# A change to a kernel

A Trainium2 kernel in raw Bass for eight cores. Each change is traced through the code before it is run; then its result is given, and at the end why.

## The inputs

From the reference program:

~~~python
kernel_name = 'mk_rec_standalone_d1_rec_r8_442ca6'
~~~

The reference program's inputs, by name, type and shape, before any split over the cores:

~~~text
r_input_ids: int32 [2048, 64]
L0_rec_item_emb: float32 [25001, 64]
L0_rec_pos_emb: float32 [64, 64]
L0_rec_ln1_g: float32 [2, 64]
L0_rec_ln1_b: float32 [2, 64]
L0_rec_Wq: float32 [2, 64, 64]
L0_rec_bq: float32 [2, 64]
L0_rec_Wk: float32 [2, 64, 64]
L0_rec_bk: float32 [2, 64]
L0_rec_Wv: float32 [2, 64, 64]
L0_rec_bv: float32 [2, 64]
L0_rec_ln2_g: float32 [2, 64]
L0_rec_ln2_b: float32 [2, 64]
L0_rec_W1: float32 [2, 64, 64]
L0_rec_b1: float32 [2, 64]
L0_rec_W2: float32 [2, 64, 64]
L0_rec_b2: float32 [2, 64]
L0_rec_lnf_g: float32 [64]
L0_rec_lnf_b: float32 [64]
L0_rec_out_item_emb: float32 [25000, 64]
~~~

## The kernel

This version passes the check below. Parts that the changes do not touch are left out, as marked.

~~~python
from contextlib import ExitStack
import concourse.bass as bass
from concourse import mybir
F32 = mybir.dt.float32
BF16 = mybir.dt.bfloat16
I32 = mybir.dt.int32
ALU = mybir.AluOpType
ACT = mybir.ActivationFunctionType
AX = mybir.AxisListType.X
P = 128
CORES = 8
LANES = 4
WIDE = 2
TILES = 8
PAIRS = TILES // 2
EPS = 1e-3
SEED = float(0x5F3759DF + 0xCB0000)
MASKED = -(2.0 ** 100)
class Steps:
    def __init__(self, sem, names):
        self.sem = sem
        self.per_pass = len(names)
        self.index = {name: i + 1 for i, name in enumerate(names)}
        assert len(self.index) == len(names)
    def at(self, n, *name):
        return n * self.per_pass + self.index[name]
    def start(self, n):
        return n * self.per_pass
def each(*names):
    return [(name, v) for name in names for v in range(WIDE)]
CHAIN = ("sum", "diff", "m2", "spread", "var64", "seed", "half", "times", "newton", "e1", "e2", "poly", "rstd")
def norm_steps(k):
    return [(name + k,) for name in CHAIN]
def recommender(nc, ids, item_emb, pos_emb, wqT, wkT, wv, w1, w2, cols, rows, out_emb, const, out):
    B, S = ids.shape
    NI, D = item_emb.shape
    NO = out_emb.shape[0]
    MASK_ID = NI - 1
    assert S == 64 and D == 64 and B % P == 0
    BATCH = 16 * LANES
    PASSES = B // BATCH
    T = B * S // P
    GROUPS = B // P
    TQ = T // P if T >= P else 1
    TR = min(T, P)
    HALF = NO // 2
    NSL = 500
    SLICES = NO // NSL
    STORES = GROUPS * SLICES // 2
    SBUFS = 7
    PG = P // BATCH
    SEQS = LANES * PASSES
    PER = 1
    LAG = 4
    RAWS = 4
    EL = 4
    PIECE = 4 * EL
    CHUNK = P * PIECE
    RAW_LOADS = -(-NO // CHUNK)
    ROUNDS = [(k, e) for k in range(RAW_LOADS) for e in range(2) if e == 0 or (k + 1) * CHUNK <= NO]
    assert HALF % NSL == 0 and (NO % CHUNK) % (2 * EL) == 0 and (NO % CHUNK) // (2 * EL) <= P
    ctx = ExitStack()
    with ctx:
        def sem(name):
            return ctx.enter_context(nc.semaphore(name))
        hid = ctx.enter_context(nc.sbuf_tensor("s_hid", [P, B], F32))
        embT = ctx.enter_context(nc.sbuf_tensor("s_embT", [P, HALF], F32))
        outs_all = ctx.enter_context(nc.sbuf_tensor("s_outs", [P, SBUFS * 2 * NSL], F32))
# ... lines 69 to 71 left out
        def sb(name, shape, dt=F32):
            return ph1.enter_context(nc.sbuf_tensor("s_" + name, shape, dt))
        ident = sb("ident", [P, P])
# ... lines 75 to 82 left out
        bd = {k: sb("bd_" + k, [P, P]) for k in ("m", "w1", "w2", "w1b", "w2b")}
        bdv = sb("bdv", [P, P])
        bdg = sb("bdg", [P, 2])
# ... lines 86 to 88 left out
        LT = sb("LT", [P, LANES, 32])
# ... lines 90 to 94 left out
        bv3 = sb("bv3", [P, PAIRS * P], BF16)
# ... lines 96 to 98 left out
        last_i = sb("last_i", [P, PASSES], I32)
        last_all = sb("last_all", [P, PASSES])
        LN = range(LANES)
        GR = range(LANES // WIDE)
        work = sb("work", [P, 14, 512])
        def slot(i):
            return work[:, i, :]
        def tiles(i):
            return work[:, i, :].rearrange("p (t f) -> p t f", f=D)
        tokens = sb("tokens", [P, SEQS, TILES, D])
        def SEQ(n, u):
            return tokens[:, n * LANES + u]
        G = [slot(v) for v in range(WIDE)]
        XN = [tiles(i) for i in (2, 3, 10, 11)]
        KT = [slot(i) for i in (4, 5, 8, 9)]
        QT = [slot(i) for i in (6, 7, 12, 13)]
        BLK = [sb(f"BLK{v}", [P, TILES, P]) for v in range(WIDE)]
        VG = sb("VG", [P, LANES, PAIRS, P])
        RES = [VG[:, u].rearrange("p x f -> p (x f)") for u in LN]
        S2 = sb("S2", [P, 2 * LANES, 512])
        S2T = [S2[:, u, :] for u in LN]
        S2Nb = sb("S2Nb", [P, WIDE, 512])
        def S2N(u, n):
            spare = u < WIDE and n % 2
            return (S2Nb[:, u, :] if spare else S2[:, LANES + u, :]).rearrange("p (t f) -> p t f", f=D)
# ... lines 124 to 132 left out
        GP = PG * D
# ... lines 134 to 141 left out
        st = {k: sb("st_" + k, [P, LANES, TILES]) for k in
              ("max", "den", "rden", "rq", "qs", "qsr", "qtok", "qrow")}
        kflag = [sb(f"kflag{g}", [P, LANES, 32]) for g in GR]
        kflagT = [sb(f"kflagT{g}", [P, P], BF16) for g in GR]
        XLM = sb("XLM", [P, D])
# ... lines 147 to 155 left out
        G2B = sb("G2B", [P, LANES, 32])
# ... lines 157 to 160 left out
        P2T = sb("P2T", [P, PAIRS, P])
        A2 = sb("A2", [P, D])
        X2a = rhat
        X2 = ph1.enter_context(nc.sbuf_tensor("s_X2", [P, PASSES, D], F32))
        pl = [ph1.enter_context(nc.psum_tensor(f"pl{u}", [P, 512], F32)) for u in LN]
        pr = ph1.enter_context(nc.psum_tensor("pr", [P, 512], F32))
        pm = ph1.enter_context(nc.psum_tensor("pm", [P, 512], F32))
        po = [ph1.enter_context(nc.psum_tensor(f"po{i}", [P, 512], F32)) for i in range(2)]
        AT_Q, AT_XL, AT_T, AT_G = P, P + WIDE * TILES, 2 * P, 3 * P
# ... lines 170 to 193 left out
        dve_g = [sem(f"dve_g{g}") for g in GR]
        act_g = [sem(f"act_g{g}") for g in GR]
        pe_g = [sem(f"pe_g{g}") for g in GR]
        dve_row = sem("dve_row")
        act_row = sem("act_row")
        pe_row = sem("pe_row")
        dve_steps = (each("cen1", "hat1") + [("qs",), ("qsr",), ("qtok",)] + [("qrow", k) for k in range(4)]
                     + [(name, v) for v in range(WIDE) for name in ("max", "shift")]
                     + [(name, v) for v in range(WIDE) for name in ("den", "rden", "rq", "prob")]
                     + each("res1", "bn2") + each("cen2", "hat2", "seq2") + [("last", 0), ("last", 1)])
        act_steps = (each("keyT", "qT") + [("kflagT",)] + each("g")
                     + each("v", "exp") + [(h, v) for v in range(WIDE) for h in ("pA", "pB")] + each("yT", "hT", "s2N"))
        pe_steps = each("keyT", "hatT") + [("kflagT",)] + each("g", "v") + [("qs",)] + each("s", "pT", "pv", "xtok", "yT", "h", "o", "s2N")
        DZ = [Steps(dve_z[g], norm_steps("") + [("kflag",)]) for g in GR]
        DY = [Steps(dve_y[g], norm_steps("")) for g in GR]
        DL = [Steps(dve_g[g], dve_steps) for g in GR]
        AL = [Steps(act_g[g], act_steps) for g in GR]
        PL = [Steps(pe_g[g], pe_steps) for g in GR]
        DR = Steps(dve_row, [("now",), ("kept",), ("xlm",), ("abn",)] + norm_steps("_a")
# ... lines 213 to 215 left out
        AR = Steps(act_row, [("qT",), ("exp",), ("a2T",)])
        PR = Steps(pe_row, [("xl",), ("qT",), ("g2",), ("s2",), ("flag",), ("p2T",), ("a2",), ("a2T",), ("o2",)])
# ... lines 218 to 222 left out
        DE = Steps(dve_end, end_steps)
        AE = Steps(act_end, [("yT",), ("hT",), ("fin",)])
        PE = Steps(pe_end, [("yT",), ("h",), ("o",), ("z",), ("fin",)])
# ... lines 226 to 229 left out
        LAST = PASSES - 1
        EARLY = 2 * 19
# ... lines 232 to 235 left out
            home.append((b, used[b]))
        ids_tiles = ids.rearrange("b s -> (b s)").rearrange("(q r p) -> r q p", r=TR, p=P)
        ids_rows = ids.rearrange("b s -> (b s)").rearrange("(c x a p) -> c a x p", x=PAIRS, a=2, p=P)
        ids_last = ids.rearrange("(n u t s) j -> u s t n j", u=LANES, t=TILES, s=2)
        def bc(ap, w=D):
            return ap.unsqueeze(2).broadcast_to([ap.shape[0], ap.shape[1], w])
        zeros = [bd["m"], bd["w1"], bd["w2"], bdv, bdg, bd["w1b"], bd["w2b"], last_i, G2B, bv3, BLK[0], BLK[1], P2T,
                 kflag[0], kflag[1], LT, X2]
        CLEARED = len(zeros) + 1
        CLEARED_ALL = CLEARED + 2 * LANES
        LOADS = 20 + 2 * LANES
        CW = [("ident", ident), ("maskid", maskid), ("later", later), ("ksel", ksel), ("rsel", rsel), ("other", other),
              ("abrow", abrow), ("ab01", ab01)]
        SET_ACT = 5
        SET_IDX, SET_KEPT = 8, 9
        SET_DVE = SET_KEPT + 2 + 3 + 7 + 3 + 2
        FILL_FIRST = 4
        def setup_sp(sp):
            sp.dma_start(ids_in[0:TR], ids_tiles[:, 0], allow_slow_non_contiguous=True).then_inc(ids_loaded, 16)
            sp.dma_start(fill_row[:], item_emb[NI - 1:NI].broadcast_to([P, D])).then_inc(fill_in, 16)
            sp.dma_start(pos[0:S, :], pos_emb).then_inc(pos_in[0], 16)
# ... lines 257 to 267 left out
            for dst, src in plain[:2]:
                sp.dma_start(dst, src, allow_slow_non_contiguous=True).then_inc(loaded, 16)
            for dst, src in plain[2:]:
                sp.dma_start(dst, src, allow_slow_non_contiguous=True).then_inc(loaded, 16)
            sp.wait_ge(cleared, CLEARED)
            for dst, src in into:
# ... lines 274 to 279 left out
        def emb_parts(load):
            left_over = NO - load * CHUNK
            return (P, PIECE) if left_over >= CHUNK else (left_over // (2 * EL), 2 * EL)
        def load_raw(act, load):
            n, items = emb_parts(load)
            if load >= RAWS:
                act.wait_ge(turned, ROUNDS.index((load - RAWS, 1)) + 1)
            act.dma_start(raw[load % RAWS][0:n, 0:items, :].rearrange("p a f -> p (a f)"),
                          out_emb[load * CHUNK:load * CHUNK + n * items].rearrange("(p a) f -> p (a f)", a=items)).then_inc(raw_in[load % RAWS], 16)
        def table_pe(pe, rounds):
            for r in rounds:
                load, e = ROUNDS[r]
                n, items = emb_parts(load)
                pe.wait_ge(raw_in[load % RAWS], 16 * (load // RAWS + 1))
                if r >= len(po):
                    pe.wait_ge(emb_put, r - len(po) + 1)
                for a in range(EL):
                    at = 2 * EL * e + 2 * a
                    m = nc.tensor.transpose(po[r % 2][:, a * P:a * P + n],
                                            raw[load % RAWS][0:n, at:at + 2, :].rearrange("p a f -> p (a f)"), ident[0:n, 0:n])
                m.then_inc(turned, 1)
        def table_act(act, rounds):
            for r in rounds:
                load, e = ROUNDS[r]
                n, items = emb_parts(load)
                at = load * CHUNK // 2
                act.wait_ge(turned, r + 1)
                nc.scalar.activation(embT[:, at:at + n * items // 2].rearrange("q (p a) -> q p a", a=items // 2)[:, :, EL * e:EL * e + EL],
                                     po[r % 2][:, :].rearrange("q (a p) -> q p a", a=EL)[:, 0:n, :], ACT.Copy).then_inc(emb_put, 1)
                if e == 1 and load + RAWS < RAW_LOADS:
                    load_raw(act, load + RAWS)
        def setup_act(act):
            act.dma_start(ident[:], const[:, 0:P]).then_inc(ident_in, 16)
            act.dma_start(cstage[:, 0:const.shape[1]], const[:, :]).then_inc(const_in, 16)
            act.wait_ge(set_pe, 2 + 4)
            nc.scalar.activation(bd["m"][0:D, 0:D], pr[0:D, 0:D], ACT.Copy, scale=0.125).then_inc(set_act, 1)
            nc.scalar.activation(bd["m"][D:P, D:P], pr[D:P, 0:D], ACT.Copy, scale=0.125).then_inc(set_act, 1)
            nc.scalar.activation(m2dup[:, 0:D], pr[0:D, 64:128], ACT.Copy, scale=0.125).then_inc(set_act, 1)
            nc.scalar.activation(m2dup[:, D:P], pr[0:D, 64:128], ACT.Copy, scale=0.125).then_inc(set_act, 1)
            nc.scalar.activation(cbias[:, :], pr[:, 128:130], ACT.Copy, scale=0.125).then_inc(set_act, 1)
        def setup_pool(pool):
            for t in zeros:
                nc.gpsimd.memset(t[:], 0).then_inc(cleared, 1)
            nc.gpsimd.memset(ones_b[:], 1.0).then_inc(cleared, 1)
            pool.wait_ge(cleared, CLEARED)
            for ab in range(2):
                for u in LN:
                    nc.gpsimd.memset(G2B[ab * D:ab * D + D, u, 16 + ab:17 + ab], 1.0).then_inc(cleared, 1)
            pool.wait_ge(cleared, CLEARED_ALL)
            pool.wait_ge(set_dve, SET_KEPT)
            for h in range(2):
                pool.wait_ge(pos_in[h], 16)
        def setup_pe(pe):
            pe.wait_ge(set_dve, 7)
            pe.wait_ge(ident_in, 16)
            nc.tensor.transpose(pl[0][:, 0:TR], idf[0:TR], ident[0:TR, 0:TR]).then_inc(set_pe, 1)
            nc.tensor.transpose(pl[1][:, 0:TR], idn[0:TR], ident[0:TR, 0:TR]).then_inc(set_pe, 1)
            pe.wait_ge(loaded, 16 * LOADS)
            nc.tensor.matmul(pr[:, 0:D], wq_d[:, 0, :], wk_s[:, 0, 0:D], start=True, stop=True).then_inc(set_pe, 1)
            nc.tensor.matmul(pr[0:D, D:P], wq_d[:, 1, 0:D], wk_s[:, 1, 0:D], start=True, stop=True).then_inc(set_pe, 1)
            for l in range(2):
                nc.tensor.matmul(pr[:, P + l:P + l + 1], wk_s[:, l, :], col[0:D, 5 + l:6 + l], start=True, stop=True).then_inc(set_pe, 1)
# ... lines 342 to 345 left out
            def done(ins):
                ins.then_inc(set_dve, 1)
                k[0] += 1
                dve.wait_ge(set_dve, k[0])
# ... lines 350 to 358 left out
            def fill(q):
                nc.vector.tensor_copy(tokens[:, q], fill_row[:].unsqueeze(1).broadcast_to([P, TILES, D])).then_inc(filled, 1)
# ... lines 361 to 368 left out
            def constants():
                dve.wait_ge(const_in, 16)
                at = 0
                for name, tile in CW:
                    if name != "ident":
                        nc.vector.tensor_copy(tile[:], cstage[:, at:at + tile.shape[1]]).then_inc(const_set, 1)
                    at += tile.shape[1]
# ... lines 376 to 417 left out
        def all_set(engine):
            engine.wait_ge(loaded, 16 * LOADS)
            engine.wait_ge(cleared, CLEARED_ALL)
            engine.wait_ge(set_act, SET_ACT)
            engine.wait_ge(const_set, len(CW) - 1)
            engine.wait_ge(set_dve, SET_DVE)
            engine.wait_ge(idflag_made, 1)
        def sequence_made(engine, n, u):
            engine.wait_ge(seq_made, (n * LANES + u + 1) * (TILES // PER))
        def flat(tile, lo=0, hi=512):
            return tile.rearrange("p t f -> p (t f)")[:, lo:hi] if len(tile.shape) == 3 else tile[:, lo:hi]
        def turn(bank, tile, pairs=PAIRS):
            for x in range(pairs):
                m = nc.tensor.transpose(bank[:, x * P:(x + 1) * P], flat(tile, x * P, (x + 1) * P), ident[:])
            return m
        def end_pe(pe, c, step):
            if step == "yT":
                pe.wait_ge(dve_end, DE.at(c, "hatb"))
                m = nc.tensor.transpose(pm[:, 0:GP], cenE.rearrange("p t f -> p (t f)"), ident[:])
            elif step == "h":
                pe.wait_ge(act_end, AE.at(c, "yT"))
                m = nc.tensor.matmul(pm[:, 0:GP], bd["w1b"][:], yTE, start=True, stop=True)
            elif step == "o":
                pe.wait_ge(act_end, AE.at(c, "hT"))
                m = nc.tensor.matmul(pm[:, 0:GP], bd["w2b"][:], hTE, start=True, stop=True)
            elif step == "z":
                pe.wait_ge(dve_end, DE.at(c, "z"))
                m = nc.tensor.transpose(pm[:, 0:GP], zE, ident[:])
            else:
                pe.wait_ge(dve_end, DE.at(c, "hatc"))
                for i in range(PG):
                    m = nc.tensor.transpose(pm[:, i * P:(i + 1) * P], hatE[:, i, :], ident[:])
            m.then_inc(pe_end, 1)
        def end_act(act, c, step):
            act.wait_ge(pe_end, PE.at(c, {"hT": "h"}.get(step, step)))
            if step == "yT":
                m = nc.scalar.activation(yTE, pm[:, 0:GP], ACT.Identity, scale=col[:, 9:10], bias=col[:, 10:11])
            elif step == "hT":
                m = nc.scalar.activation(hTE, pm[:, 0:GP], ACT.Relu, bias=col[:, 7:8])
            else:
                m = nc.scalar.activation(finE, pm[:, 0:PG * P], ACT.Identity, scale=col[:, 12:13], bias=col[:, 13:14])
            m.then_inc(act_end, 1)
# ... lines 460 to 477 left out
        def end_dve(dve, c, step):
            if step == "b":
                if c == 0:
                    dve.wait_ge(pe_g[0], PL[0].at(LAST, "s2N", WIDE - 1))
                dve.wait_ge(dve_row, DR.at(PG * c + PG - 1, "x2"))
                end_norm(dve, c, "b", X2[:, PG * c:PG * c + PG, :])
            elif step == "z":
                dve.wait_ge(pe_end, PE.at(c, "o"))
                nc.vector.scalar_tensor_tensor(out=zE, in0=pm[:, 0:GP], scalar=col[:, 11:12], in1=yTE,
                                               op0=ALU.add, op1=ALU.add).then_inc(dve_end, 1)
            elif step == "c":
                dve.wait_ge(pe_end, PE.at(c, "z"))
                nc.vector.tensor_tensor(zmE, pm[:, 0:GP].rearrange("p (t f) -> p t f", f=D),
                                        bc(last_all[:, PG * c:PG * c + PG]), ALU.mult).then_inc(dve_end, 1)
                dve.wait_ge(dve_end, DE.at(c, "zm"))
                end_norm(dve, c, "c", zmE)
            else:
                dve.wait_ge(act_end, AE.at(c, "fin"))
                for i in range(PG):
                    n = c * PG + i
                    m = nc.vector.tensor_copy(hid[:, n * BATCH:(n + 1) * BATCH].rearrange("p (u t s) -> p u s t", u=LANES, s=2),
                                              finE[:, i * P:(i + 1) * P].rearrange("p (u s t) -> p u s t", u=LANES, t=TILES)[:, :, 0:2, :])
                m.then_inc(dve_end, 1)
        def multiply(pe, group):
            for k in group:
                c, j, half = k // SLICES, k % SLICES // 2, k % 2
                b, use = home[k]
                if k % SLICES == 0:
                    pe.wait_ge(dve_end, DE.at(c, "hid"))
                    pe.wait_ge(emb_put, len(ROUNDS))
                if k == 0:
                    pe.wait_ge(act_g[0], AL[0].at(LAST, "s2N", WIDE - 1))
                if k == EARLY:
                    pe.wait_ge(act_g[1], AL[1].at(LAST, "s2N", WIDE - 1))
                if use > 1:
                    pe.wait_ge(left[b], use - 1)
                at = slice(half * D, half * D + D)
                nc.tensor.matmul(banks[b][:, 0:NSL], hid[at, c * P:(c + 1) * P], embT[at, j * NSL:(j + 1) * NSL],
                                 start=True, stop=True).then_inc(product, 1)
        def leave(engine, group):
            for k in group:
                b, use = home[k]
                q = k // 2
                if q >= SBUFS:
                    engine.wait_ge(stored[q % SBUFS], 16 * (q // SBUFS))
                engine.wait_ge(product, k + 1)
                to = outs[q % SBUFS].rearrange("p (n h) -> p n h", h=2)[:, :, k % 2]
                if engine is nc.scalar:
                    m = nc.scalar.activation(to, banks[b][:, 0:NSL], ACT.Copy)
                else:
                    m = nc.vector.tensor_copy(to, banks[b][:, 0:NSL])
                m.then_inc(left[b], 1)
        def half_pe(pe, first=None, second=None, rows=None, done=None, end=None, slices={}, table=((), ())):
            def point(name):
                return slices.get(name, ())
# ... lines 533 to 538 left out
            if second is not None:
                for v, u in lanes2:
                    pe.wait_ge(dve_g[g2], DL[g2].at(n2, "prob", v))
                    turn(pl[u], XN[u]).then_inc(pe_g[g2], 1)
            if first is not None:
                for v, u in lanes:
                    if not (isinstance(n, int) and n == 0):
                        pe.wait_ge(act_g[g], AL[g].start(n))
                    sequence_made(pe, n, u)
                    turn(pl[u], SEQ(n, u)).then_inc(pe_g[g], 1)
            if rows is not None:
                for gg in GR:
                    pe.wait_ge(dve_g[gg], DL[gg].at(rows, "last", 1))
                if first is not None:
                    pe.wait_ge(dve_g[1 - g], DL[1 - g].at(n, "qs"))
                for u in LN:
                    m = nc.tensor.matmul(pm[32 * u:32 * u + 32, AT_XL:AT_XL + D], LT[:, u, :], dupI[:], start=True, stop=True)
                m.then_inc(pe_row, 1)
            table_pe(pe, table[0])
            if done is not None:
                multiply(pe, point("a2"))
                pe.wait_ge(dve_row, DR.at(done, "p2T", PAIRS - 1))
                for u in LN:
                    for x in range(PAIRS):
                        m = nc.tensor.matmul(pr[32 * u:32 * u + 32, 0:P], P2T[:, x, 32 * u:32 * u + 32],
                                             S2N(u, done)[:, 2 * x:2 * x + 2, :].rearrange("p t f -> p (t f)"),
                                             start=(x == 0), stop=(x == PAIRS - 1), skip_group_check=True)
                m.then_inc(pe_row, 1)
            if end is not None:
                end_pe(pe, end, "yT")
            if second is not None:
                for v, u in lanes2:
                    pe.wait_ge(act_g[g2], AL[g2].at(n2, "pB", v))
                    for t in range(TILES):
                        ab, x = t % 2, t // 2
                        m = nc.tensor.matmul(pl[u][64 * ab:64 * ab + 64, x * P:(x + 1) * P], VG[:, u, x, D * ab:D * ab + D], BLK[v][:, t, :],
                                             start=True, stop=True, skip_group_check=True)
                    m.then_inc(pe_g[g2], 1)
            if first is not None:
                for v, u in lanes:
                    pe.wait_ge(act_g[g], AL[g].at(n, "keyT", v))
                    pe.wait_ge(dve_g[g], DL[g].at(n, "hat1", v))
                    turn(pl[u], XN[u]).then_inc(pe_g[g], 1)
                pe.wait_ge(dve_z[g], DZ[g].at(n, "kflag"))
                if rows is not None:
                    pe.wait_ge(dve_row, DR.at(rows, "xlm"))
                elif g == 1:
                    pe.wait_ge(dve_g[0], DL[0].at(n, "qs"))
                elif n > 0:
                    pe.wait_ge(dve_g[1], DL[1].at(n - 1, "qs"))
                if done is not None:
                    pe.wait_ge(dve_row, DR.at(done, "g2"))
                nc.tensor.transpose(pm[:, 0:P], kflag[g][:].rearrange("p u t -> p (u t)"), ident[:]).then_inc(pe_g[g], 1)
            if done is not None:
                pe.wait_ge(dve_row, DR.at(done, "a2"))
                nc.tensor.transpose(pr[0:D, 0:P], A2[:], ident[:]).then_inc(pe_row, 1)
            if end is not None:
                multiply(pe, point("h"))
                end_pe(pe, end, "h")
            if second is not None:
                for v, u in lanes2:
                    pe.wait_ge(dve_g[g2], DL[g2].at(n2, "res1", v))
                    turn(pl[u], RES[u]).then_inc(pe_g[g2], 1)
            if end is not None:
                multiply(pe, point("o"))
                end_pe(pe, end, "o")
                multiply(pe, point("z"))
                end_pe(pe, end, "z")
            if first is not None:
                for v, u in lanes:
                    pe.wait_ge(act_g[g], AL[g].at(n, "qT", v))
                    nc.tensor.matmul(pl[u][:], bd["m"][:], QT[u][:], start=True, stop=True).then_inc(pe_g[g], 1)
            if done is not None:
                pe.wait_ge(act_row, AR.at(done, "a2T"))
                nc.tensor.matmul(pr[:, P:P + D], rT[:], wv2[:], start=True, stop=True).then_inc(pe_row, 1)
                multiply(pe, point("o2"))
            def values(v, u):
                pe.wait_ge(act_g[g], AL[g].at(n, "g", v))
                nc.tensor.matmul(pl[u][:], ones_b[:], bv3[:], start=True, stop=False, skip_group_check=True)
                for x in range(PAIRS):
                    m = nc.tensor.matmul(pl[u][:, x * P:(x + 1) * P], KT[u][:, x * P:(x + 1) * P], bdv[:],
                                         start=False, stop=(x == PAIRS - 1), skip_group_check=True)
                m.then_inc(pe_g[g], 1)
            def query_sums():
                pe.wait_ge(act_g[g], AL[g].at(n, "kflagT"))
                for v, u in lanes:
                    for x in range(PAIRS):
                        at = AT_Q + v * TILES + 2 * x
                        m = nc.tensor.matmul(pm[:, at:at + 2], KT[u][:, x * P:(x + 1) * P], bdg[:],
                                             start=True, stop=True, skip_group_check=True)
                m.then_inc(pe_g[g], 1)
            def scores(v, u):
                pe.wait_ge(act_g[g], AL[g].at(n, "v", v))
                nc.tensor.matmul(pl[u][:], maskid[:], later[:], start=True, stop=False, skip_group_check=True)
                for x in range(PAIRS):
                    nc.tensor.matmul(pl[u][:, x * P:(x + 1) * P], ksel[32 * v:32 * v + TILES, x * P:(x + 1) * P],
                                     kflagT[g][32 * v:32 * v + TILES, :], start=False, stop=False, skip_group_check=True)
                for k in range(TILES):
                    for ab in range(2):
                        h = slice(64 * ab, 64 * ab + 64)
                        m = nc.tensor.matmul(pl[u][h, k * S:(k + 1) * S], G[v][h, k * S:(k + 1) * S], KT[u][h, k * S:(k + 1) * S],
                                             start=False, stop=(k == TILES - 1), skip_group_check=True)
                m.then_inc(pe_g[g], 1)
# ... lines 642 to 672 left out
            if second is not None:
                for v, u in lanes2:
                    pe.wait_ge(act_g[g2], AL[g2].at(n2, "yT", v))
                    nc.tensor.matmul(pl[u][:], bd["w1"][:], QT[u][:], start=True, stop=True).then_inc(pe_g[g2], 1)
            if end is not None:
                multiply(pe, point("fin"))
                end_pe(pe, end, "fin")
            if second is not None:
                for v, u in lanes2:
                    pe.wait_ge(act_g[g2], AL[g2].at(n2, "hT", v))
                    nc.tensor.matmul(pl[u][:], bd["w2"][:], KT[u][:], start=True, stop=True).then_inc(pe_g[g2], 1)
            if second is not None:
                for v, u in lanes2:
                    pe.wait_ge(dve_g[g2], DL[g2].at(n2, "seq2", v))
                    for x in range(PAIRS):
                        m = nc.tensor.transpose(pl[u][:, x * P:(x + 1) * P], S2T[u][:, x * P:(x + 1) * P], ident[:])
                    m.then_inc(pe_g[g2], 1)
            if rows is not None:
                multiply(pe, point("p2T"))
                pe.wait_ge(act_row, AR.at(rows, "exp"))
                for x in range(PAIRS):
                    m = nc.tensor.transpose(pr[:, x * P:(x + 1) * P], P2[:, x * P:(x + 1) * P], ident[:])
                m.then_inc(pe_row, 1)
            multiply(pe, point("rest"))
        def half_act(act, first=None, second=None, rows=None, done=None, end=None, slices={}, table=((), ())):
            def point(name):
                return slices.get(name, ())
            if second is not None:
                g2, n2 = second
                lanes2 = [(v, g2 * WIDE + v) for v in range(WIDE)]
                for v, u in lanes2:
                    act.wait_ge(pe_g[g2], PL[g2].at(n2, "pT", v))
                    for s in range(2):
                        h = slice(64 * s, 64 * s + 64)
                        nc.scalar.activation(BLK[v][h, :, h], pl[u][h, :].rearrange("p (k i) -> p k i", i=S),
                                             ACT.Copy).then_inc(act_g[g2], 1)
            if first is not None:
                g, n = first
                lanes = [(v, g * WIDE + v) for v in range(WIDE)]
                for v, u in lanes:
                    act.wait_ge(pe_g[g], PL[g].at(n, "keyT", v))
                    nc.scalar.activation(KT[u][:], pl[u][:], ACT.Copy).then_inc(act_g[g], 1)
            table_act(act, table[0])
            if end is not None:
# ... lines 717 to 720 left out
            if first is not None:
                for v, u in lanes:
                    act.wait_ge(pe_g[g], PL[g].at(n, "hatT", v))
                    nc.scalar.activation(QT[u][:], pl[u][:], ACT.Identity, scale=col[:, 0:1], bias=col[:, 1:2]).then_inc(act_g[g], 1)
                act.wait_ge(pe_g[g], PL[g].at(n, "kflagT"))
                nc.scalar.activation(kflagT[g][:], pm[:, 0:P], ACT.Copy).then_inc(act_g[g], 1)
            if done is not None:
                leave(nc.scalar, point("a2"))
                act.wait_ge(pe_row, PR.at(done, "a2T"))
                nc.scalar.activation(rT[:], pr[0:D, 0:P], ACT.Copy).then_inc(act_row, 1)
                leave(nc.scalar, point("o2"))
            if first is not None:
                for v, u in lanes:
                    act.wait_ge(pe_g[g], PL[g].at(n, "g", v))
                    nc.scalar.activation(G[v][:], pl[u][:], ACT.Identity, bias=cbias[:, 0:1]).then_inc(act_g[g], 1)
            if first is not None:
                for v, u in lanes:
                    act.wait_ge(pe_g[g], PL[g].at(n, "v", v))
                    nc.scalar.activation(VG[:, u].rearrange("p x f -> p (x f)"), pl[u][:], ACT.Copy).then_inc(act_g[g], 1)
            table_act(act, table[1])
            if rows is not None:
                leave(nc.scalar, point("q"))
                act.wait_ge(pe_row, PR.at(rows, "qT"))
                nc.scalar.activation(rT[:], pm[0:D, AT_T:AT_T + P], ACT.Copy).then_inc(act_row, 1)
                leave(nc.scalar, point("s2"))
                leave(nc.scalar, point("flag"))
            if second is not None:
                for v, u in lanes2:
                    act.wait_ge(pe_g[g2], PL[g2].at(n2, "yT", v))
                    nc.scalar.activation(QT[u][:], pl[u][:], ACT.Identity, scale=col[:, 2:3], bias=col[:, 3:4]).then_inc(act_g[g2], 1)
            def weights_exp(v, u):
                act.wait_ge(dve_g[g], DL[g].at(n, "shift", v))
                nc.scalar.activation(XN[u][:], XN[u][:], ACT.Exp).then_inc(act_g[g], 1)
            if first is not None:
                weights_exp(*lanes[0])
# ... lines 756 to 760 left out
            if second is not None:
                for v, u in lanes2:
                    act.wait_ge(pe_g[g2], PL[g2].at(n2, "h", v))
                    nc.scalar.activation(KT[u][:], pl[u][:], ACT.Relu, bias=col[:, 4:5]).then_inc(act_g[g2], 1)
            if first is not None and rows is not None:
                weights_exp(*lanes[1])
# ... lines 767 to 770 left out
            if second is not None:
                for v, u in lanes2:
                    act.wait_ge(pe_g[g2], PL[g2].at(n2, "s2N", v))
                    nc.scalar.activation(flat(S2N(u, n2)), pl[u][:], ACT.Copy).then_inc(act_g[g2], 1)
            leave(nc.scalar, point("rest"))
        def norm_step(dve, name, b, e, sem, at):
# ... lines 777 to 804 left out
                dve.wait_ge(sem, at("e1"))
                m = nc.vector.tensor_tensor(b["tmp"], b["tmp"], b["rho"], ALU.mult)
            elif name == "poly":
                dve.wait_ge(sem, at("e2"))
# ... lines 809 to 813 left out
        def half_dve(dve, first=None, second=None, rows=None, done=None, end=None, slices={}, table=((), ())):
# ... lines 815 to 822 left out
            def row_chain(i):
                if rows is not None and i < len(CHAIN):
                    norm_step(dve, CHAIN[i], {q: rs[q][:] for q in rs}, lambda k: rbn[:, k:k + 1], dve_row,
                              lambda step: DR.at(rows, step + "_a"))
            def token_stats(v, u):
                sequence_made(dve, n, u)
                for t in range(TILES):
                    m = nc.vector.bn_stats(bn[:, u, 1, t, :], SEQ(n, u)[:, t, :])
                m.then_inc(dve_b[g], 1)
            def first_norm():
                token_stats(*lanes[0])
                token_stats(*lanes[1])
                dve.wait_ge(dve_b[g], n * WIDE + WIDE)
                for name in CHAIN:
                    norm_step(dve, name, {q: sz[q][:, mine, 1, :] for q in sz}, lambda i: bn[:, mine, 1, :, i],
                              dve_z[g], lambda step: DZ[g].at(n, step))
                for v, u in lanes:
                    nc.vector.scalar_tensor_tensor(out=XN[u][:], in0=bc(sz["sum"][:, u, 1, :]), scalar=-0.5, in1=SEQ(n, u),
                                                   op0=ALU.mult, op1=ALU.add).then_inc(dve_g[g], 1)
                nc.vector.tensor_scalar(kflag[g][:, 0:WIDE, 0:TILES], sz["sum"][:, mine, 1, :], 0.0, None, ALU.is_equal).then_inc(dve_z[g], 1)
                for v, u in lanes:
                    dve.wait_ge(dve_z[g], DZ[g].at(n, "rstd"))
                    dve.wait_ge(dve_g[g], DL[g].at(n, "cen1", v))
                    nc.vector.tensor_tensor(XN[u][:], XN[u][:], bc(sz["rstd"][:, u, 1, :]), ALU.mult).then_inc(dve_g[g], 1)
            def attention_stats(v, u, chain):
                dve.wait_ge(pe_g[g2], PL[g2].at(n2, "xtok", v))
                for t in range(TILES):
                    m = nc.vector.bn_stats(bn[:, u, 0, t, :], pl[u][:, t * D:(t + 1) * D])
                    if t == TILES - 1:
                        m.then_inc(dve_g[g2], 1)
                    if t % 2:
                        row_chain(chain + t // 2)
            def residual(v, u):
                dve.wait_ge(pe_g[g2], PL[g2].at(n2, "pv", v))
                nc.vector.tensor_tensor(flat(RES[u]), pl[u][:], QT[u][:], ALU.add).then_inc(dve_g[g2], 1)
            def center(v, u):
                nc.vector.scalar_tensor_tensor(out=XN[u][:], in0=bc(sz["sum"][:, u, 0, :]), scalar=-0.5,
                                               in1=pl[u][:].rearrange("p (t f) -> p t f", f=D),
                                               op0=ALU.mult, op1=ALU.add).then_inc(dve_g[g2], 1)
            def scale(v, u):
                dve.wait_ge(dve_g[g2], DL[g2].at(n2, "cen2", v))
                nc.vector.tensor_tensor(XN[u][:], XN[u][:], bc(sz["rstd"][:, u, 0, :]), ALU.mult).then_inc(dve_g[g2], 1)
            def shifted_scores(v, u):
                dve.wait_ge(pe_g[g], PL[g].at(n, "s", v))
                nc.vector.tensor_reduce(st["max"][:, u, :], pl[u][:].rearrange("p (k j) -> p k j", j=S), AX, ALU.max).then_inc(dve_g[g], 1)
                dve.wait_ge(dve_g[g], DL[g].at(n, "max", v))
                nc.vector.scalar_tensor_tensor(out=XN[u][:], in0=pl[u][:].rearrange("p (k j) -> p k j", j=S), scalar=MASKED,
                                               in1=bc(st["max"][:, u, :]), op0=ALU.max, op1=ALU.subtract).then_inc(dve_g[g], 1)
            def query_mask(step):
                if step == "half":
                    dve.wait_ge(pe_g[g], PL[g].at(n, "qs"))
                    nc.vector.scalar_tensor_tensor(out=st["qs"][:, mine, :], in0=sz["sum"][:, mine, 1, :], scalar=gsum[:, 0:1],
                                                   in1=pm[:, AT_Q:AT_Q + WIDE * TILES].rearrange("p (u t) -> p u t", t=TILES),
                                                   op0=ALU.mult, op1=ALU.add).then_inc(dve_g[g], 1)
                elif step == "times":
                    dve.wait_ge(dve_g[g], DL[g].at(n, "qs"))
                    nc.vector.tensor_tensor(st["qsr"][:, mine, :], st["qs"][:, mine, :], sz["rstd"][:, mine, 1, :], ALU.mult).then_inc(dve_g[g], 1)
                elif step == "newton":
                    dve.wait_ge(dve_g[g], DL[g].at(n, "qsr"))
                    nc.vector.tensor_scalar(st["qtok"][:, mine, :], st["qsr"][:, mine, :], gsum[:, 1:2], 0.0, ALU.add, ALU.not_equal).then_inc(dve_g[g], 1)
                elif step in ("e1", "e2"):
                    s = 0 if step == "e1" else 1
                    dve.wait_ge(dve_g[g], DL[g].at(n, "qtok"))
                    for ab in range(2):
                        nc.vector.tensor_copy(st["qrow"][64 * ab:64 * ab + 64, mine, s::2],
                                              st["qtok"][64 * s:64 * s + 64, mine, ab::2]).then_inc(dve_g[g], 1)
            def softmax_weights(v, u):
                dve.wait_ge(act_g[g], AL[g].at(n, "exp", v))
                nc.vector.tensor_reduce(st["den"][:, u, :], XN[u][:], AX, ALU.add).then_inc(dve_g[g], 1)
                dve.wait_ge(dve_g[g], DL[g].at(n, "den", v))
                nc.vector.reciprocal(st["rden"][:, u, :], st["den"][:, u, :]).then_inc(dve_g[g], 1)
                dve.wait_ge(dve_g[g], DL[g].at(n, "rden", v))
                nc.vector.tensor_tensor(st["rq"][:, u, :], st["rden"][:, u, :], st["qrow"][:, u, :], ALU.mult).then_inc(dve_g[g], 1)
                dve.wait_ge(dve_g[g], DL[g].at(n, "rq", v))
                nc.vector.tensor_tensor(XN[u][:], XN[u][:], bc(st["rq"][:, u, :]), ALU.mult).then_inc(dve_g[g], 1)
            def next_layer(v, u):
                dve.wait_ge(pe_g[g2], PL[g2].at(n2, "o", v))
                nc.vector.scalar_tensor_tensor(out=S2T[u], in0=pl[u][:], scalar=col[:, 8:9], in1=QT[u],
                                               op0=ALU.add, op1=ALU.add).then_inc(dve_g[g2], 1)
            def last_tokens():
                dve.wait_ge(dve_g[g2], DL[g2].at(n2, "seq2", WIDE - 1))
                if n2 > 0:
                    dve.wait_ge(pe_row, PR.at(n2 - 1, "xl"))
                for ab in range(2):
                    h = slice(64 * ab, 64 * ab + 64)
                    nc.vector.tensor_copy(LT[h, mine2, 0:16].rearrange("p u (s x a) -> p u s x a", s=2, a=2)[:, :, :, :, ab],
                                          S2[h, mine2, :].rearrange("p u (x s k) -> p u s x k", s=2, k=S)[:, :, :, :, S - 1]).then_inc(dve_g[g2], 1)
# ... lines 910 to 913 left out
            if done is not None:
# ... lines 915 to 918 left out
                nc.vector.scalar_tensor_tensor(out=A2[:], in0=pr[:, D:P], scalar=rs["rb"][:, 0:1], in1=A2[:],
                                               op0=ALU.mult, op1=ALU.add).then_inc(dve_row, 1)
            if rows is not None:
                nc.vector.tensor_copy(last_now[:], last_all[:, bass.ds(rows, 1)]).then_inc(dve_row, 1)
# ... lines 923 to 927 left out
                nc.vector.bn_stats(rbn[:], XLM[:]).then_inc(dve_row, 1)
                dve.wait_ge(dve_row, DR.at(rows, "abn"))
                row_chain(0)
                row_chain(1)
                row_chain(2)
            if second is not None:
                residual(*lanes2[0])
                row_chain(3)
                residual(*lanes2[1])
                row_chain(4)
                if end is not None:
                    end_dve(dve, end, "z")
                attention_stats(*lanes2[0], chain=5)
                attention_stats(*lanes2[1], chain=9)
            elif end is not None:
# ... lines 943 to 946 left out
            if done is not None:
                dve.wait_ge(pe_row, PR.at(done, "o2"))
                nc.vector.tensor_tensor(X2a[:], pr[:, P:P + D], row[:, 2, :], ALU.add).then_inc(dve_row, 1)
                dve.wait_ge(dve_row, DR.at(done, "x2a"))
                nc.vector.scalar_tensor_tensor(out=X2[:, bass.ds(done, 1), :].rearrange("p n f -> p (n f)"), in0=X2a[:],
                                               scalar=rs["qm"][:, 0:1], in1=Q2[:], op0=ALU.mult, op1=ALU.add).then_inc(dve_row, 1)
            if rows is not None:
                nc.vector.tensor_scalar(rs["mean"][:], rs["sum"][:], 0.5, None, ALU.mult).then_inc(dve_row, 1)
            if second is not None:
                dve.wait_ge(dve_g[g2], DL[g2].at(n2, "bn2", WIDE - 1))
            for name in CHAIN:
                if second is not None:
# ... lines 959 to 1027 left out
        def cut(*counts, at):
            slices = {}
            for name, count in counts:
                slices[name] = range(at, at + count)
                at += count
            return slices
        SHARE = 5
        def share(i):
            mine = range(min(i * SHARE, len(ROUNDS)), min(i * SHARE + SHARE, len(ROUNDS)))
            return mine[0:2], mine[2:]
        TAIL = range(SLICES, GROUPS * SLICES)
        EVEN, ODD = TAIL[0::2], TAIL[1::2]
# ... lines 1040 to 1054 left out
        with nc.Block() as block:
            @block.sync
            def _(sp):
                setup_sp(sp)
                for q in range(STORES):
                    for item in (2 * q, 2 * q + 1):
                        sp.wait_ge(left[home[item][0]], home[item][1])
                    c, at = 2 * q // SLICES, 2 * q % SLICES * NSL
                    sp.dma_start(out[c * P:(c + 1) * P, at:at + 2 * NSL], outs[q % SBUFS]).then_inc(stored[q % SBUFS], 16)
                for b in range(SBUFS):
                    sp.wait_ge(stored[b], 16 * len(range(b, STORES, SBUFS)))
            @block.gpsimd
            def _(pool):
# ... lines 1068 to 1071 left out
                def gather(i):
                    q, t = i // TILES, i % TILES
                    if t == 0:
                        pool.wait_ge(filled, q + 1)
                    nc.gpsimd.indirect_dma_start(
                        out=tokens[:, q, t, :], out_offset=None, in_=item_emb,
                        in_offset=bass.IndirectOffsetOnAxis(ap=idx_all[:, i:i + 1], axis=0),
                        bounds_check=last_item, oob_is_err=False).then_inc(gathered[q % 2][t // PER], 16)
                def place(j):
                    q, t = j * PER // TILES, j * PER % TILES
                    here = tokens[:, q, t:t + PER, :]
                    pool.wait_ge(gathered[q % 2][t // PER], (q // 2 + 1) * (16 * PER))
                    nc.gpsimd.tensor_tensor(here, here, pos[:].unsqueeze(1).broadcast_to([P, PER, D]), ALU.add).then_inc(pos_added, 1)
                    pool.wait_ge(pos_added, j + 1)
                    nc.gpsimd.tensor_tensor(here, here, bc(kept_all[:, j * PER:(j + 1) * PER]), ALU.mult).then_inc(seq_made, 1)
                GATHERS = SEQS * TILES
# ... lines 1088 to 1093 left out
            def _(act):
                setup_act(act)
                all_set(act)
                for load in range(RAWS):
                    load_raw(act, load)
                all_halves(half_act, act)
                leave(nc.scalar, EVEN)
            @block.tensor
            def _(pe):
                setup_pe(pe)
                all_set(pe)
                all_halves(half_pe, pe)
                multiply(pe, TAIL)
            @block.vector
            def _(dve):
                setup_dve(dve)
                all_set(dve)
                all_halves(half_dve, dve)
                leave(nc.vector, ODD)
# ... lines 1113 to 1116 left out
    ident = np.eye(P)
# ... lines 1118 to 1131 left out
def kernel(**inputs):
# ... lines 1133 to 1150 left out
    aps = [nc.dram_tensor(f"in_{k}", (v[0] if k == "ids" else v).shape, mybir.dt.from_np(v.dtype), kind="ExternalInput").ap() for k, v in arrays.items()]
    users = x["r_input_ids"].shape[0] // CORES
    shape = (users, x["out_item_emb"].shape[0])
    out = nc.dram_tensor("out_scores", shape, F32, kind="ExternalOutput").ap()
# ... lines 1155 to 1158 left out
~~~

## The check

Each version is built for the chip and then run in the instruction-level simulator with its race detector on. The run must end, and the outputs must be finite and agree with the reference within bounds. A version can fail by a data race, a semaphore race, a deadlock, NaN or inf, wrong values, a read of memory that it has not written, or a refusal by the build. The simulator fills memory that was never written with NaN and refuses most reads of bytes that still belong to an earlier tile.

## Change 1, to the kernel above

~~~diff
--- before.py
+++ after.py
@@ -112,9 +112,8 @@
         XN = [tiles(i) for i in (2, 3, 10, 11)]
         KT = [slot(i) for i in (4, 5, 8, 9)]
         QT = [slot(i) for i in (6, 7, 12, 13)]
-        BLK = [sb(f"BLK{v}", [P, TILES, P]) for v in range(WIDE)]
+        PT = [sb(f"PT{v}", [P, 512]) for v in range(WIDE)]
         VG = sb("VG", [P, LANES, PAIRS, P])
-        RES = [VG[:, u].rearrange("p x f -> p (x f)") for u in LN]
         S2 = sb("S2", [P, 2 * LANES, 512])
         S2T = [S2[:, u, :] for u in LN]
         S2Nb = sb("S2Nb", [P, WIDE, 512])
@@ -197,13 +196,13 @@
         dve_row = sem("dve_row")
         act_row = sem("act_row")
         pe_row = sem("pe_row")
-        dve_steps = (each("cen1", "hat1") + [("qs",), ("qsr",), ("qtok",)] + [("qrow", k) for k in range(4)]
+        dve_steps = (each("cen1", "hat1") + [("qs",), ("qsr",), ("qtok",)]
                      + [(name, v) for v in range(WIDE) for name in ("max", "shift")]
                      + [(name, v) for v in range(WIDE) for name in ("den", "rden", "rq", "prob")]
-                     + each("res1", "bn2") + each("cen2", "hat2", "seq2") + [("last", 0), ("last", 1)])
+                     + each("bn2") + each("cen2", "hat2", "seq2") + [("last", 0), ("last", 1)])
         act_steps = (each("keyT", "qT") + [("kflagT",)] + each("g")
-                     + each("v", "exp") + [(h, v) for v in range(WIDE) for h in ("pA", "pB")] + each("yT", "hT", "s2N"))
-        pe_steps = each("keyT", "hatT") + [("kflagT",)] + each("g", "v") + [("qs",)] + each("s", "pT", "pv", "xtok", "yT", "h", "o", "s2N")
+                     + each("v") + [("qrow", k) for k in range(4)] + each("exp") + each("pT", "yT", "hT", "s2N"))
+        pe_steps = each("keyT", "hatT") + [("kflagT",)] + each("g", "v") + [("qs",)] + each("s", "pT", "xtok", "yT", "h", "o", "s2N")
         DZ = [Steps(dve_z[g], norm_steps("") + [("kflag",)]) for g in GR]
         DY = [Steps(dve_y[g], norm_steps("")) for g in GR]
         DL = [Steps(dve_g[g], dve_steps) for g in GR]
@@ -239,7 +238,7 @@
         ids_last = ids.rearrange("(n u t s) j -> u s t n j", u=LANES, t=TILES, s=2)
         def bc(ap, w=D):
             return ap.unsqueeze(2).broadcast_to([ap.shape[0], ap.shape[1], w])
-        zeros = [bd["m"], bd["w1"], bd["w2"], bdv, bdg, bd["w1b"], bd["w2b"], last_i, G2B, bv3, BLK[0], BLK[1], P2T,
+        zeros = [bd["m"], bd["w1"], bd["w2"], bdv, bdg, bd["w1b"], bd["w2b"], last_i, G2B, bv3, P2T,
                  kflag[0], kflag[1], LT, X2]
         CLEARED = len(zeros) + 1
         CLEARED_ALL = CLEARED + 2 * LANES
@@ -568,11 +567,16 @@
                 end_pe(pe, end, "yT")
             if second is not None:
                 for v, u in lanes2:
-                    pe.wait_ge(act_g[g2], AL[g2].at(n2, "pB", v))
+                    pe.wait_ge(act_g[g2], AL[g2].at(n2, "pT", v))
+                    for x in range(PAIRS):
+                        nc.tensor.matmul(pl[u][:, x * P:(x + 1) * P], QT[u][:, x * P:(x + 1) * P], ident[:],
+                                         start=(x == 0), stop=False, skip_group_check=True)
                     for t in range(TILES):
-                        ab, x = t % 2, t // 2
-                        m = nc.tensor.matmul(pl[u][64 * ab:64 * ab + 64, x * P:(x + 1) * P], VG[:, u, x, D * ab:D * ab + D], BLK[v][:, t, :],
-                                             start=True, stop=True, skip_group_check=True)
+                        for s in range(2):
+                            h = slice(64 * s, 64 * s + 64)
+                            m = nc.tensor.matmul(pl[u][h, t * D:(t + 1) * D], PT[v][h, t * S:(t + 1) * S],
+                                                 VG[h, u].rearrange("p x f -> p (x f)")[:, t * D:(t + 1) * D],
+                                                 start=False, stop=(t == TILES - 1), skip_group_check=True)
                     m.then_inc(pe_g[g2], 1)
             if first is not None:
                 for v, u in lanes:
@@ -595,10 +599,6 @@
             if end is not None:
                 multiply(pe, point("h"))
                 end_pe(pe, end, "h")
-            if second is not None:
-                for v, u in lanes2:
-                    pe.wait_ge(dve_g[g2], DL[g2].at(n2, "res1", v))
-                    turn(pl[u], RES[u]).then_inc(pe_g[g2], 1)
             if end is not None:
                 multiply(pe, point("o"))
                 end_pe(pe, end, "o")
@@ -702,10 +702,7 @@
                 lanes2 = [(v, g2 * WIDE + v) for v in range(WIDE)]
                 for v, u in lanes2:
                     act.wait_ge(pe_g[g2], PL[g2].at(n2, "pT", v))
-                    for s in range(2):
-                        h = slice(64 * s, 64 * s + 64)
-                        nc.scalar.activation(BLK[v][h, :, h], pl[u][h, :].rearrange("p (k i) -> p k i", i=S),
-                                             ACT.Copy).then_inc(act_g[g2], 1)
+                    nc.scalar.activation(PT[v][:], pl[u][:], ACT.Copy).then_inc(act_g[g2], 1)
             if first is not None:
                 g, n = first
                 lanes = [(v, g * WIDE + v) for v in range(WIDE)]
@@ -744,6 +741,13 @@
                 nc.scalar.activation(rT[:], pm[0:D, AT_T:AT_T + P], ACT.Copy).then_inc(act_row, 1)
                 leave(nc.scalar, point("s2"))
                 leave(nc.scalar, point("flag"))
+            if first is not None:
+                act.wait_ge(dve_g[g], DL[g].at(n, "qtok"))
+                mine = slice(g * WIDE, (g + 1) * WIDE)
+                for s in range(2):
+                    for ab in range(2):
+                        nc.scalar.activation(st["qrow"][64 * ab:64 * ab + 64, mine, s::2], st["qtok"][64 * s:64 * s + 64, mine, ab::2],
+                                             ACT.Copy).then_inc(act_g[g], 1)
             if second is not None:
                 for v, u in lanes2:
                     act.wait_ge(pe_g[g2], PL[g2].at(n2, "yT", v))
@@ -852,9 +856,6 @@
                         m.then_inc(dve_g[g2], 1)
                     if t % 2:
                         row_chain(chain + t // 2)
-            def residual(v, u):
-                dve.wait_ge(pe_g[g2], PL[g2].at(n2, "pv", v))
-                nc.vector.tensor_tensor(flat(RES[u]), pl[u][:], QT[u][:], ALU.add).then_inc(dve_g[g2], 1)
             def center(v, u):
                 nc.vector.scalar_tensor_tensor(out=XN[u][:], in0=bc(sz["sum"][:, u, 0, :]), scalar=-0.5,
                                                in1=pl[u][:].rearrange("p (t f) -> p t f", f=D),
@@ -880,18 +881,13 @@
                 elif step == "newton":
                     dve.wait_ge(dve_g[g], DL[g].at(n, "qsr"))
                     nc.vector.tensor_scalar(st["qtok"][:, mine, :], st["qsr"][:, mine, :], gsum[:, 1:2], 0.0, ALU.add, ALU.not_equal).then_inc(dve_g[g], 1)
-                elif step in ("e1", "e2"):
-                    s = 0 if step == "e1" else 1
-                    dve.wait_ge(dve_g[g], DL[g].at(n, "qtok"))
-                    for ab in range(2):
-                        nc.vector.tensor_copy(st["qrow"][64 * ab:64 * ab + 64, mine, s::2],
-                                              st["qtok"][64 * s:64 * s + 64, mine, ab::2]).then_inc(dve_g[g], 1)
             def softmax_weights(v, u):
                 dve.wait_ge(act_g[g], AL[g].at(n, "exp", v))
                 nc.vector.tensor_reduce(st["den"][:, u, :], XN[u][:], AX, ALU.add).then_inc(dve_g[g], 1)
                 dve.wait_ge(dve_g[g], DL[g].at(n, "den", v))
                 nc.vector.reciprocal(st["rden"][:, u, :], st["den"][:, u, :]).then_inc(dve_g[g], 1)
                 dve.wait_ge(dve_g[g], DL[g].at(n, "rden", v))
+                dve.wait_ge(act_g[g], AL[g].at(n, "qrow", 3))
                 nc.vector.tensor_tensor(st["rq"][:, u, :], st["rden"][:, u, :], st["qrow"][:, u, :], ALU.mult).then_inc(dve_g[g], 1)
                 dve.wait_ge(dve_g[g], DL[g].at(n, "rq", v))
                 nc.vector.tensor_tensor(XN[u][:], XN[u][:], bc(st["rq"][:, u, :]), ALU.mult).then_inc(dve_g[g], 1)
@@ -931,9 +927,7 @@
                 row_chain(1)
                 row_chain(2)
             if second is not None:
-                residual(*lanes2[0])
                 row_chain(3)
-                residual(*lanes2[1])
                 row_chain(4)
                 if end is not None:
                     end_dve(dve, end, "z")
~~~

### Trace

1. The hunks, in order.
- Buffers: `BLK` (2 × [P, 8, 128]) becomes `PT` (2 × [P, 512]); the `RES` view of `VG` goes.
- Steps: DVE loses four `qrow` and `res1`; ACT gains `qrow` 0..3 after `v`, and `pA`/`pB` become `pT`; PE loses `pv`.
- `zeros` loses `BLK[0]` and `BLK[1]`.
- PE, second group: after ACT `pT`, four matmuls of `QT[u]` with `ident`, then 16 matmuls of `PT` with `VG`, all into bank `pl[u]`. The transposes of `RES` go.
- ACT: one copy `pl[u]` to `PT[v]`; later four copies of `qtok` into `qrow`.
- DVE: `residual` and the `e1`/`e2` copies go; a wait on `qrow` 3 is added before `rq`.

2. Step counts per pass. ACT emits keyT 2, qT 2, kflagT 1, g 2, v 2, qrow 4, exp 2, pT 2, yT 2, hT 2, s2N 2 = 23. The list gives 4+1+2+2+4+2+8 = 23, with `qrow` 12..15, `exp` 16..17 and `pT` 18..19. In program order the new block stands after the `v` loop and before `weights_exp`, both for group g, while `yT` in between belongs to g2 on the other semaphore. PE: 4+1+4+1+14 = 24, and `xtok` is incremented once per lane by the last `m`. DVE: 4+3+4+8+2+6+2 = 29, with nothing emitted for the removed names in printed code. For n = 0 `pT` of v = 0 is 18, for n = 1 it is 41, for n = LAST it is 23·LAST + 18; the ACT order meets each exactly. No miscount.

3. Is the layout of `PT` right? `scores` writes `pl[u][64*ab+i, k*64+j]`, with k = 2x+s because `KT` has columns x·128 + s·64 + j. `turn` of `XN` moves (s, j) to the partition and (ab, i) to the column: partition 64s+j, column x·128+64ab+i = t·64+i, t = 2x+ab. So `PT[v][h, t*S:(t+1)*S]` is [j, i] of sequence s in tile t. `values` gives `VG` partition 64s+j, column x·128+64ab+f = t·64+f. The product lhsT.T @ rhs is [i, f] at partitions 64s, columns t·64. First trip t=0, s=0: rows 0..63, columns 0..63. Middle t=3, s=1: partitions 64..127, columns 192..255 (x=1, ab=1). Last t=7, s=1: columns 448..511. This is the token layout that the removed transpose of `RES` produced, and `attention_stats` reads `t*D:(t+1)*D`. It agrees.

4. Residual. `QT[u]` holds (ab, f) on partitions and x·128+p in columns. `QT_x.T @ ident` puts token p on partition p and x·128+64ab+f in columns. It is the same token layout, so the sum equals the old `RES` transposed.

5. Do the written bits work out? x=0 has `start=True`: per the Trainium skill's PSUM page it clears the bits of the whole 2 KiB bank in all four quadrants, and writes columns 0..127. x=1..3 have `start=False` and find clear bits, so they overwrite old `pT` data in columns 128..511. The 16 products then find set bits everywhere and add. No second start occurs within the bank, so no partial sum is lost.

6. Do row tiles collide in one bank? s=0 contracts rows 0..63 and writes partitions 0..63; s=1 contracts rows 64..127 and writes 64..127. The same page puts a collision at one bank × quadrant; these two occupy different quadrants. The K=128 matmuls span everything, followed by the halves; `scores` has the same form, and the page describes the collision between row tiles of one tiling mode, which this is not. M=64 outputs on start partition 0 or 64 match their column tiles.

7. Bank `pl[u]` between engines. ACT reads `pT` and PE waits `AL[g2].at(n2, "pT", v)` before overwriting. DVE reads after `PL ... "xtok"`. The next PE write, `yT`, comes after `hat2` in DVE order (the wait is in left-out lines), and DVE's `center` read precedes `hat2`. Ordered as before.

8. Lifetimes. `PT[v]` is shared by both groups. Its next ACT write waits for the next half's PE `pT`, issued after this half's `xtok`; matmuls complete in program order, so the read is over. `VG[:, u]` is next written by ACT `v`, after PE `v` of n+1, which follows `xtok`. `QT[u]` is overwritten by ACT `yT` after PE `yT`, also behind `xtok`. For the reads, ACT value `pT` lies above `qT` and `v` on one semaphore, so both writes are done. `PT` is written in full before reading, so dropping the memset is harmless; `CLEARED` follows `len(zeros)`.

9. New ACT copies. Source `st["qtok"][64s:64s+64, mine, ab::2]` and destination `st["qrow"][64ab:.., mine, s::2]` are both [64, 2, 4], fp32 in SBUF, starting at partition 0 or 64. The removed DVE copies had the same patterns. The Trainium skill does not say that an ACT input and output must start at one partition. The four writes cover both halves and both parities, so `rq` reads only written bytes. RAW: wait on `qtok`. `rq` waits `qrow` 3 (value 15), already implied by the `exp` wait (16 or 17). WAR: DVE rewrites `qtok` at n+1 only after passing that wait; ACT rewrites `qrow` at n+1 after `qtok` of n+1, which follows `rq` of n, itself waited for before `prob`.

10. Can ACT's wait on `qtok` close a cycle? `qtok` needs `qs`, which needs PE `qs`, whose function waits only for ACT `kflagT`, an earlier ACT instruction. DVE reaches `newton` after `attention_stats` of g2 (PE `xtok`, ACT `pT`, earlier) and, with `done`, PE `o2` (ACT `a2T`, earlier). ACT's next item, `yT` of g2, needs DVE `hat2`, which needs the chain's `rstd`, itself behind `newton`. The call order of `query_sums` in PE and of the row steps in DVE is left out; printed waits show no need for an ACT item after the new block before `qtok`.

11. Removed DVE work. `residual` carried waits on PE `pv` only for its own operands. `end_dve "z"` now comes earlier and waits PE `o`, which needs end `h` and ACT `hT`, none of which needs `res1`. Row chain steps 3 and 4 now stand adjacent like 0, 1, 2; `norm_step`'s waits are partly left out, and the printed ones wait on the named step itself rather than relying on spacing.

12. Space shrinks: 8192 bytes of `BLK` per partition against 4096 of `PT`. Any use of `BLK`, `RES` or `pv` in left-out lines cannot be checked; printed code has none left.

13. Weighing. Counts, layout, bits, lifetimes and operands all close. The riskiest new access is the PE accumulation in `pl[u]` over old `pT` data, closed by `start=(x == 0)` and the wait on ACT `pT`. Next is the new ACT wait on `qtok`, closed except for unseen order. The forecast is that the version passes.

Verdict before the run: it passes the check (chance of passing: 85 in 100).

### Result

The version passed the check. It also gave the right result on a Trainium2 chip.

## Why change 1 passed

A near version deadlocked:

~~~text
DeadlockException: Deadlock detected!
simulate(): machine quiescent with 64 timeline(s) still parked — deadlock:
  core 0 I-103: parked on SemWait { wait: SyncWait { sync_type: semaphore, id: 159, ant_name: Some("left0"), wait_mode: sem_ge_imm, wait_value: Some(1), wait_reg: None }, receive_overhead_ns: 0 }
  core 0 I-1392: parked on SemWait { wait: SyncWait { sync_type: semaphore, id: 151, ant_name: Some("pe_g1"), wait_mode: sem_ge_imm, wait_value: Some(89), wait_reg: None }, receive_overhead_ns: 8 }
[cut]
~~~

From that version to this one:

~~~diff
--- before.py
+++ after.py
@@ -571,5 +571,5 @@
                     for x in range(PAIRS):
                         nc.tensor.matmul(pl[u][:, x * P:(x + 1) * P], QT[u][:, x * P:(x + 1) * P], ident[:],
-                                         start=True, stop=False, skip_group_check=True)
+                                         start=(x == 0), stop=False, skip_group_check=True)
                     for t in range(TILES):
                         for s in range(2):
@@ -600,4 +600,9 @@
                 multiply(pe, point("h"))
                 end_pe(pe, end, "h")
+            if end is not None:
+                multiply(pe, point("o"))
+                end_pe(pe, end, "o")
+                multiply(pe, point("z"))
+                end_pe(pe, end, "z")
             if first is not None:
                 for v, u in lanes:
~~~

The riskiest place is the shared bank `pl[u]`. Four `QT` products put down the residual, then sixteen `PT` products with `start=False` must add to it. By the PSUM skill page, a start clears the written bits of the whole 2 KiB bank in the quadrants it writes. `start=(x == 0)` clears once. With the near version's `start=True`, the x=3 start would clear the bits set for x=0, 1 and 2, so the attention products of tiles 0 to 5 would overwrite the residual. No run shows this: the near version hung first.

What it did show comes from the code and the message. Its `half_pe` lacked `end_pe(pe, end, "o")` and `end_pe(pe, end, "z")`. `end_dve` still waits `PE.at(c, "o")`, which is 3 for c=0, while PE had only counted `yT` and `h`, and PE at `fin` would wait for DVE's `hatc`. DVE stops before `attention_stats`, so PE likely never issues this half's first-layer `yT`. The parked `pe_g1` value 89 is 3·24+17, exactly `yT` of lane 0 in pass 3. The parked `left0` value 1 is the first store's wait. The rule is that every awaited count needs an issued increment. The passing version keeps both calls.

The trace in hindsight. The forecast was right. Step 5 decided the accumulation, and its reading of the bits holds. Step 2 is false where it says "`qrow` 12..15, `exp` 16..17 and `pT` 18..19": keyT, qT, kflagT, g and v make 9, so they are 10..13, 14..15 and 16..17. `pT` of lane 0 is then 16, 39 and 23·LAST+16, not "18", "41" and "23·LAST + 18". Step 9 repeats it: `qrow` 3 is 13, not "value 15", and `exp` is 14 or 15, not "16 or 17". The total of 23 and the order stand. Step 11 never quoted the PE calls for `o` and `z`, where the near version hung. Steps 7, 10, 11 and 12 leaned on left-out lines; the pass settles their doubts for the simulator, and the chip gave the right result.

To carry over. When a matmul group replaces separate transposes in one PSUM bank, check that only its first matmul in each bank × quadrant has start. When a neighbouring block is removed, check that each count another engine still awaits is still issued.
